# Rescheduling the hand-over from the first feed-forward pass to attention: RoPE steps, batch 1 layer-norm, and early batch 1 transposes

A Trainium2 kernel in raw Bass, reviewed for correctness before it was run.

## The reference

~~~python
import numpy as np
import jax
import jax.numpy as jnp
def _softmax(x, axis=-1):
    return jax.nn.softmax(x, axis=axis)
def _gelu(x):
    return jax.nn.gelu(x, approximate=True)
def _silu(x):
    return jax.nn.silu(x)
def _sigmoid(x):
    return jax.nn.sigmoid(x)
def _layernorm(x, axis=-1, eps=1e-05):
    m = jnp.mean(x, axis=axis, keepdims=True)
    v = jnp.var(x, axis=axis, keepdims=True)
    return (x - m) / jnp.sqrt(v + eps)
def _scatter_add(tgt, idx, src, axis=0):
    return tgt.at[idx].add(src)
def _segment_sum(src, seg, n):
    return jax.ops.segment_sum(src, seg, n)
kernel_name = 'mk_macaron_d1_jaxref_r8_12f43a'
def setup_inputs(seed: int=0):
    np.random.seed(seed)
    _w = jnp.asarray
    def _L0_attn_setup():
        import jax, jax.numpy as jnp
        import numpy as np
        def _rope_cos_sin(m, d, dtype=jnp.float32):
            i = jnp.arange(d // 2, dtype=dtype)
            theta = jnp.power(jnp.asarray(10000.0, dtype), -2.0 * (i - 1.0) / d)
            pos = jnp.arange(m, dtype=dtype)
            ang = pos[:, None] * theta[None, :]
            return (jnp.cos(ang), jnp.sin(ang))
        def _rotate(t, cos, sin):
            te = t[..., 0::2]
            to = t[..., 1::2]
            re = te * cos + to * sin
            ro = -te * sin + to * cos
            return jnp.stack((re, ro), axis=-1).reshape(t.shape)
        key = jax.random.key(seed)
        k1, k2, k3, k4 = jax.random.split(key, 4)
        b, m, d = (4, 256, 128)
        scale = 1.0 / np.sqrt(d)
        return {'x': jax.random.normal(k1, (b, m, d), dtype=jnp.float32), 'w_q': jax.random.normal(k2, (d, d), dtype=jnp.float32) * scale, 'w_k': jax.random.normal(k3, (d, d), dtype=jnp.float32) * scale, 'w_v': jax.random.normal(k4, (d, d), dtype=jnp.float32) * scale}
    _L0_attn_in = _L0_attn_setup()
    def _L0_ffn_setup():
        import jax, jax.numpy as jnp
        import numpy as np
        from jax import lax
        DIM = 128
        INTER = 64
        N_EXPERTS = 16
        TOPK = 4
        ROUTE_SCALE = 2.5
        VOCAB = 4000
        def _silu_and_mul(gu):
            gate, up = jnp.split(gu, 2, axis=-1)
            return jax.nn.silu(gate) * up
        key = jax.random.key(seed)
        ks = jax.random.split(key, 8)
        x = jax.random.normal(ks[0], (2, 64, DIM), dtype=jnp.float32)
        input_ids = jax.random.randint(ks[1], (2, 64), 0, VOCAB)
        s = 0.02
        gate_w = jax.random.normal(ks[2], (N_EXPERTS, DIM), dtype=jnp.float32) * s
        gate_b = jax.random.normal(ks[3], (N_EXPERTS,), dtype=jnp.float32) * s
        w13 = jax.random.normal(ks[4], (N_EXPERTS, 2 * INTER, DIM), dtype=jnp.float32) * s
        w2 = jax.random.normal(ks[5], (N_EXPERTS, DIM, INTER), dtype=jnp.float32) * s
        w13_s = jax.random.normal(ks[6], (2 * INTER, DIM), dtype=jnp.float32) * s
        w2_s = jax.random.normal(ks[7], (DIM, INTER), dtype=jnp.float32) * s
        return {'x': x, 'input_ids': input_ids, 'gate_w': gate_w, 'gate_b': gate_b, 'w13': w13, 'w2': w2, 'w13_s': w13_s, 'w2_s': w2_s}
    _L0_ffn_in = _L0_ffn_setup()
    _d = {'L0_attn_x': _L0_attn_in['x'], 'L0_attn_w_q': _L0_attn_in['w_q'], 'L0_attn_w_k': _L0_attn_in['w_k'], 'L0_attn_w_v': _L0_attn_in['w_v'], 'L0_ffn_input_ids': _L0_ffn_in['input_ids'], 'L0_ffn_gate_w': _L0_ffn_in['gate_w'], 'L0_ffn_gate_b': _L0_ffn_in['gate_b'], 'L0_ffn_w13': _L0_ffn_in['w13'], 'L0_ffn_w2': _L0_ffn_in['w2'], 'L0_ffn_w13_s': _L0_ffn_in['w13_s'], 'L0_ffn_w2_s': _L0_ffn_in['w2_s']}
    _x0 = _d['L0_attn_x']
    _d['L0_attn_x'] = jax.random.normal(jax.random.fold_in(jax.random.key(seed), 1), (8, 1024, 128), dtype=_x0.dtype)
    del _x0
    return _d
def reference(L0_attn_x, L0_attn_w_q, L0_attn_w_k, L0_attn_w_v, L0_ffn_input_ids, L0_ffn_gate_w, L0_ffn_gate_b, L0_ffn_w13, L0_ffn_w2, L0_ffn_w13_s, L0_ffn_w2_s):
    def _L0_attn_ref(x, w_q, w_k, w_v):
        import jax, jax.numpy as jnp
        import numpy as np
        def _rope_cos_sin(m, d, dtype=jnp.float32):
            i = jnp.arange(d // 2, dtype=dtype)
            theta = jnp.power(jnp.asarray(10000.0, dtype), -2.0 * (i - 1.0) / d)
            pos = jnp.arange(m, dtype=dtype)
            ang = pos[:, None] * theta[None, :]
            return (jnp.cos(ang), jnp.sin(ang))
        def _rotate(t, cos, sin):
            te = t[..., 0::2]
            to = t[..., 1::2]
            re = te * cos + to * sin
            ro = -te * sin + to * cos
            return jnp.stack((re, ro), axis=-1).reshape(t.shape)
        b, m, d = x.shape
        q = jnp.einsum('bmd,ed->bme', x, w_q)
        k = jnp.einsum('bmd,ed->bme', x, w_k)
        v = jnp.einsum('bmd,ed->bme', x, w_v)
        cos, sin = _rope_cos_sin(m, d, x.dtype)
        q_rot = _rotate(q, cos, sin)
        k_rot = _rotate(k, cos, sin)
        scores = jnp.einsum('bqd,bkd->bqk', q_rot, k_rot) / jnp.sqrt(jnp.asarray(d, x.dtype))
        causal = jnp.tril(jnp.ones((m, m), dtype=bool))
        scores = jnp.where(causal[None], scores, jnp.asarray(-jnp.inf, scores.dtype))
        attn = jax.nn.softmax(scores, axis=-1)
        return jnp.einsum('bqk,bkd->bqd', attn, v)
    def _L0_ffn_ref(x, input_ids, gate_w, gate_b, w13, w2, w13_s, w2_s):
        import jax, jax.numpy as jnp
        import numpy as np
        from jax import lax
        DIM = 128
        INTER = 64
        N_EXPERTS = 16
        TOPK = 4
        ROUTE_SCALE = 2.5
        VOCAB = 4000
        def _silu_and_mul(gu):
            gate, up = jnp.split(gu, 2, axis=-1)
            return jax.nn.silu(gate) * up
        B, S, D = x.shape
        xt = x.reshape(-1, D)
        T = xt.shape[0]
        scores = jax.nn.sigmoid(xt.astype(jnp.float32) @ gate_w.T)
        biased = scores + gate_b
        _, idx = lax.top_k(biased, TOPK)
        w = jnp.take_along_axis(scores, idx, axis=-1)
        w = w / jnp.sum(w, axis=-1, keepdims=True)
        w = w * ROUTE_SCALE
        comb = jnp.zeros((T, N_EXPERTS), jnp.float32)
        comb = comb.at[jnp.arange(T)[:, None], idx].add(w)
        comb = comb.astype(x.dtype)
        def expert_body(y, args):
            w13_e, w2_e, c_e = args
            h = _silu_and_mul(xt @ w13_e.T)
            return (y + c_e[:, None] * (h @ w2_e.T), None)
        y, _ = lax.scan(expert_body, jnp.zeros_like(xt), (w13, w2, comb.T))
        y = y + _silu_and_mul(xt @ w13_s.T) @ w2_s.T
        return y.astype(x.dtype).reshape(B, S, D)
    x = L0_attn_x
    x = x + 0.5 * _L0_ffn_ref(_layernorm(x, axis=-1), L0_ffn_input_ids, L0_ffn_gate_w, L0_ffn_gate_b, L0_ffn_w13, L0_ffn_w2, L0_ffn_w13_s, L0_ffn_w2_s)
    x = x + _L0_attn_ref(_layernorm(x, axis=-1), L0_attn_w_q, L0_attn_w_k, L0_attn_w_v)
    x = x + 0.5 * _L0_ffn_ref(_layernorm(x, axis=-1), L0_ffn_input_ids, L0_ffn_gate_w, L0_ffn_gate_b, L0_ffn_w13, L0_ffn_w2, L0_ffn_w13_s, L0_ffn_w2_s)
    return x
_drawn_inputs = setup_inputs
def setup_inputs(seed=0):
    import zlib
    import numpy as np
    out = dict(_drawn_inputs(seed))
    spreads = {}
    factors = {'L0_ffn_gate_w': 8.0,
     'L0_ffn_gate_b': 8.0,
     'L0_ffn_w13': 8.0,
     'L0_ffn_w2': 8.0,
     'L0_ffn_w13_s': 8.0,
     'L0_ffn_w2_s': 8.0}
    for name, (base, spread) in spreads.items():
        noise = np.random.default_rng([zlib.crc32(name.encode()), seed]).standard_normal(out[name].shape)
        drawn = base * np.exp(spread * noise) if base else spread * noise
        out[name] = jnp.asarray(drawn.astype(out[name].dtype))
    for name, factor in factors.items():
        out[name] = (out[name] * factor).astype(out[name].dtype)
    return out
~~~

## The kernel before

This version passed the check below.

Parts that the change does not touch are left out, as marked.

~~~python
from contextlib import ExitStack
import numpy as np
import concourse.bass as bass
from concourse import mybir
P = 128
B, M, D = 8, 1024, 128
INTER, NEXP, TOPK = 64, 16, 4
ROUTE_SCALE = 2.5
EPS = 1e-5
TILE = 512
NB = TILE // P
TILES = B * M // TILE
PAIRS = NEXP * INTER // P
UNITS = PAIRS + 1
QB = M // P
SCORE_SCALE = float(1.0 / np.sqrt(np.float32(D)))
MASKED = -3.0e38
SENTINEL, TAKEN = -3.0e38, 3.0e38
TINY = 1.0e-30
ROUTE = 13
PT_CHUNKS = 12
F32 = mybir.dt.float32
F32R = mybir.dt.float32r
ALU = mybir.AluOpType
ACT = mybir.ActivationFunctionType
AX_X = mybir.AxisListType.X
G_BANK, U_BANK, YT_BANK, Y_BANK, T_BANK = (0, 1), (2, 3), 4, (5, 6), 7
PT_BANK, O_BANK, M_BANK = 4, 6, (5, 7)
STEP_ITEMS = [[("xnT", 0), ("xnT", 1)], [("qkv", 0), ("qkv", 1), ("qkv", 2)], [("qkv", 3), ("qkv", 4), ("qkT", 0)],
              [("qkv", 5), ("qkT", 1)], [("qkv", 6), ("qkv", 7), ("probT", 4)],
              [("qkT", 2), ("probT", 5)], [("qkT", 3), ("probT", 6)], [("probT", 7)]]
SLOTS = [item for step in STEP_ITEMS for item in step]
FIRST_STEPS = [[("qkv", 0), ("xnT", 1)], [], [("qkv", 1), ("qkv", 2)], [], [("qkv", 3), ("qkv", 4)],
               [("qkT", 0)], [("qkv", 5)], [("qkv", 6), ("qkT", 1)], [("qkv", 7)]]
FIRST_BANK = {("xnT", 0): 7, ("qkv", 0): 4, ("xnT", 1): 7, ("qkv", 1): 4, ("qkv", 2): 7, ("qkv", 3): 5, ("qkv", 4): 7,
              ("qkT", 0): 5, ("qkv", 5): 7, ("qkv", 6): 5, ("qkT", 1): 7, ("qkv", 7): 5, ("qkT", 2): 7, ("qkT", 3): 5}
SIN_STEPS = [[], [0], [], [1], [2], [3], [4], [5], [6]]
XN_STEPS = [[], [], [], [], [0, 1, 2], [3], [4, 5], [6, 7], []]
XNT_STEP = 6
def m_bank(item, prologue=False):
    return FIRST_BANK[item] if prologue else M_BANK[SLOTS.index(item) % 2]
def step_items(step):
    items = STEP_ITEMS[step]
    at = items.index(("probT", step)) if step >= NB else 1
    return items[:at], [item for item in items[at:] if item[0] != "probT"]
ROPE_BUFS = 4
LAG = 3
EARLY = 2
COMB_LOADS = 4
def macaron(nc, x, w13T, w2T, wqkvT, gwT, gate_b, ident_d, mask_d, cos_d, sin_d, comb_d, out):
    x_v = x.rearrange("b (n p) d -> p (b n) d", p=P)
    out_v = out.rearrange("b (n p) d -> p (b n) d", p=P)
    with ExitStack() as ctx:
        def sb(name, shape, dt=F32):
            return ctx.enter_context(nc.sbuf_tensor(name, shape, dt))
        def sem(name):
            return ctx.enter_context(nc.semaphore(name))
        bank = ctx.enter_context(nc.psum_tensor("bank", [P, 8, 512], F32))
        X = sb("X", [P, (B + 1) * QB, D])
# ... lines 60 to 69 left out
        mask = sb("mask", [P, P], F32R)
        ident_r = sb("ident_r", [P, P], F32R)
        cos = sb("cos", [P, QB, 2, D])
        sin = sb("sin", [P, QB, 2, D])
        neg_half = sb("neg_half", [P, QB])
        stats = sb("stats", [P, QB, 6])
        mv = sb("mv", [P, QB, 2])
        var_eps = sb("var_eps", [P, QB])
        rstd = sb("rstd", [P, QB])
        neg_one = sb("neg_one", [P, QB])
        neg_mean = sb("neg_mean", [P, QB])
        neg_shift = sb("neg_shift", [P, QB])
        xn = sb("xn", [P, QB, D])
        xh = [sb(f"xh{q}", [P, TILE], F32R) for q in range(3)]
        xl = [sb(f"xl{q}", [P, TILE], F32R) for q in range(3)]
        xh_half, xl_half = (xh[2], xh[0]), (xl[2], xl[0])
        def route_scratch(at, width):
            return bank[:, T_BANK, at:at + NB * width].rearrange("p (n e) -> p n e", n=NB)
        logit0 = route_scratch(128, NEXP)
        gsilu = route_scratch(192, NEXP)
        score = route_scratch(256, NEXP)
        wsel = route_scratch(320, NEXP)
        top8 = route_scratch(384, 8)
        away0 = sb("away0", [P, NB, NEXP])
        logit = sb("logit", [P, NB, NEXP])
# ... lines 95 to 200 left out
        early = slice(0, 2 * EARLY), slice(2 * EARLY, 2 * UNITS - 1)
        def wait(eng, s, n):
            if not isinstance(n, int) or n > 0:
                eng.wait_ge(s, n)
# ... lines 205 to 259 left out
        def _(pool):
            nc.gpsimd.memset(neg_half[:], -0.5).then_inc(consts_set, 1)
            nc.gpsimd.memset(neg_one[:], -1.0).then_inc(consts_set, 1)
            nc.gpsimd.memset(take[:], SENTINEL).then_inc(consts_set, 1)
            nc.gpsimd.memset(biased[:], SENTINEL).then_inc(consts_set, 1)
            nc.gpsimd.memset(comb[:], 0.0).then_inc(consts_set, 1)
            nc.gpsimd.memset(X[:, B * QB:, :], 0.0).then_inc(consts_set, 1)
            pool.wait_ge(consts_set, 2)
            def low_half(lo, f, hi, done):
                nc.gpsimd.tensor_tensor(lo, f, hi.bitcast(F32), ALU.subtract).then_inc(done, 1)
            def ffn_rstd(T):
                pool.wait_ge(var_done, ln_count(T))
                nc.gpsimd.tensor_tensor(neg_mean[:, 0:NB], mv[:, 0:NB, 0], neg_one[:, 0:NB], ALU.mult).then_inc(neg_mean_done, 1)
                nc.gpsimd.tensor_tensor(rstd[:, 0:NB], var_eps[:, 0:NB], neg_half[:, 0:NB],
                                        ALU.pow).then_inc(rstd_done, 1)
                pool.wait_ge(neg_mean_done, ln_count(T))
                pool.wait_ge(rstd_done, ln_count(T))
                nc.gpsimd.tensor_tensor(neg_shift[:, 0:NB], neg_mean[:, 0:NB], rstd[:, 0:NB], ALU.mult).then_inc(neg_shift_done, 1)
            def ffn_tile(T, q, last=False, first_batch=None):
                for j in range(UNITS):
# ... lines 280 to 282 left out
                            rope_sin(0, 0, n)
                    if j == 0:
                        wait(pool, h_lo_done, UNITS * T)
                    elif j == PAIRS:
                        pool.wait_ge(h_lo_done, UNITS * T + j)
                        if last and first_batch is not None:
                            pool.wait_ge(rope_s_done, QB - 1)
                    pool.wait_ge(h_hi_done, UNITS * T + j + 1)
                    if j < PAIRS:
                        low_half(h_l[k][:], h[g], h_h[k][:], h_lo_done)
                    else:
                        low_half(h_h[k][INTER:P, :], h[g][0:INTER, :], h_h[k][0:INTER, :], h_lo_done)
                    if j == 2 and first_batch is not None:
                        attn_shift(first_batch)
                    elif j == 2 and not last:
                        ffn_rstd(T + 2)
            def ffn(base):
                ffn_rstd(base)
                ffn_rstd(base + 1)
                if base == 0:
                    pool.wait_ge(w13_hi[1], 1)
                    low_half(w13_l[:, early[1], :], w13_f[:, early[1], :], w13_h[:, early[1], :], w13_split[1])
                    pool.wait_ge(w2_hi, 1)
                    low_half(w2_l[:], w2_f, w2_h[:], w2_split)
                ffn_tile(base, 0)
                if base == 0:
                    pool.wait_ge(h_lo_done, UNITS)
                    pool.wait_ge(wqkv_hi, 1)
                    low_half(wqkv_l[:], wqkv_f, wqkv_h[:], wqkv_split)
                first = base == 0
# ... lines 313 to 315 left out
                if first:
                    ffn_tile(TILES - 3, 1)
                    ffn_tile(TILES - 2, 0, False, 0)
                    pool.wait_ge(attn_loaded, 16 * 4)
                    ffn_tile(TILES - 1, 1, True, 1)
                    pool.wait_ge(h_lo_done, UNITS * TILES)
                    rope_sin(0, 0, QB - 1)
                else:
                    ffn_tile(base + TILES - 1, 1, True)
                pool.wait_ge(h_lo_done, UNITS * (base + TILES))
            def attn_rstd(b):
                pool.wait_ge(a_var_done, b + 1)
                nc.gpsimd.tensor_tensor(rstd[:], var_eps[:], neg_half[:], ALU.pow).then_inc(a_rstd_done, 1)
            def attn_shift(b):
                pool.wait_ge(a_var_done, b + 1)
                wait(pool, a_xn_done, 2 * b)
                nc.gpsimd.tensor_tensor(neg_mean[:], mv[:, :, 0], neg_one[:], ALU.mult).then_inc(a_neg_mean_done, 1)
                nc.gpsimd.tensor_tensor(rstd[:], var_eps[:], neg_half[:], ALU.pow).then_inc(a_rstd_done, 1)
                pool.wait_ge(a_neg_mean_done, b + 1)
                pool.wait_ge(a_rstd_done, b + 1)
                nc.gpsimd.tensor_tensor(neg_shift[:], neg_mean[:], rstd[:], ALU.mult).then_inc(a_neg_shift_done, 1)
            def rope_sin(b, p, n):
                s = n % ROPE_BUFS
                pool.wait_ge(qkv_done, QB * b + n + 1)
                wait(pool, rot_done, QB * b + n - ROPE_BUFS + 1)
                src = qkv[p][:, n, 0:2 * D].rearrange("p (w i e) -> p w i e", w=2, e=2)[:, :, :, ::-1]
                nc.gpsimd.tensor_tensor(rope_s[s][:].rearrange("p w (i e) -> p w i e", e=2), src,
                                        sin[:, n, :, :].rearrange("p w (i e) -> p w i e", e=2),
                                        ALU.mult).then_inc(rope_s_done, 1)
            def attn_prep(b, p):
                for n in range(QB):
                    rope_sin(b, p, n)
                    if n == QB - 1:
# ... lines 349 to 356 left out
        def _(act):
            def copy(dst, src):
                return nc.scalar.activation(dst, src, ACT.Copy)
            def ffn_xn(T, Tx, n):
                if n == 0:
                    act.wait_ge(neg_shift_done, ln_count(T))
                    wait(act, xnT_ready, T)
                ins = nc.scalar.activation(xn[:, n, :], X[:, bass.ds(NB * Tx + n, 1), :].rearrange("p a d -> p (a d)"),
                                           ACT.Identity, bias=neg_shift[:, n:n + 1], scale=rstd[:, n:n + 1])
# ... lines 366 to 373 left out
            def ffn_combT(T, q):
                act.wait_ge(combT_ready, T + 1)
                wait(act, comb_written, 16 * (T - 1))
                copy(combT[q][:], bank[0:NEXP * NB, T_BANK, 0:P]).then_inc(combT_done, 1)
            def ffn_silu(T, q, j):
# ... lines 379 to 382 left out
                else:
                    wait(act, h_done, UNITS * T)
                    nc.scalar.activation(silu[0:INTER, :], bank[0:INTER, G_BANK[g], :], ACT.Silu).then_inc(silu_done, 1)
            def ffn_h_hi(T, q, j):
                rows = P if j < PAIRS else INTER
                act.wait_ge(h_done, UNITS * T + j + 1)
                wait(act, down_done, UNITS * T + j - 2)
                copy(h_h[j % 3][0:rows, :], h[(q + j) % 2][0:rows, :]).then_inc(h_hi_done, 1)
            def ffn_yT(T, q):
                act.wait_ge(down_done, UNITS * (T + 1))
                wait(act, y_ready, T)
                copy(yT, bank[:, Y_BANK[q], :]).then_inc(yT_done, 1)
            def attn_xn(b, n):
                act.wait_ge(a_neg_shift_done, b + 1)
                if b == 0:
                    act.wait_ge(xnT_ready, TILES)
                else:
                    act.wait_ge(a_xnT_ready, 2 * (b - 1) + n // NB + 1)
                ins = nc.scalar.activation(xn[:, n, :], X[:, QB * b + n, :], ACT.Identity, bias=neg_shift[:, n:n + 1],
                                           scale=rstd[:, n:n + 1])
                if n % NB == NB - 1:
                    ins.then_inc(a_xn_done, 1)
            def ffn_tile(T, Tx, q, first, last, first_batch=None):
                for j in range(UNITS):
                    if j == 0 and not last:
                        ffn_xh(T + 1, 1 - q)
                    if j == 6 and not last:
                        ffn_combT(T + 1, 1 - q)
                    ffn_silu(T, q, j)
                    if j >= 1:
                        ffn_h_hi(T, q, j - 1)
                    elif not first:
# ... lines 415 to 432 left out
            def ffn(base):
# ... lines 434 to 455 left out
                    copy(ident_r[:], ident[:]).then_inc(consts_rounded, 1)
                with act.Fori(0, TILES // 2 - (2 if start else 1)) as k:
                    ffn_tile(base + 2 * k + 1, 2 * k + 1, 1, False, False)
                    ffn_tile(base + 2 * k + 2, 2 * k + 2, 0, False, False)
                T = base + TILES - 1
                if start:
                    ffn_tile(T - 2, T - 2, 1, False, False)
                    ffn_tile(T - 1, T - 1, 0, False, False, 0)
                ffn_tile(T, TILES - 1, 1, False, True, 1 if start else None)
                ffn_h_hi(T, 1, UNITS - 1)
                if start:
                    attn_item(("qkv", 7), 0, 0, True)
                    attn_exp(0, 0, 0)
                    attn_item(("qkT", 2), 0, 0, True)
                ffn_yT(T, 1)
            def attn_item(item, b, p, prologue=False):
                kind, n = item
                m = m_bank(item, prologue)
                if kind == "xnT":
                    act.wait_ge(a_xnT_ready, 2 * b + n + 1)
                    copy(xh_half[n][:], bank[:, m, :]).then_inc(a_xh_done, 1)
                elif kind == "qkv":
                    act.wait_ge(qkv_ready, QB * b + n + 1)
                    copy(qkv[p][:, n, :], bank[:, m, 0:3 * D]).then_inc(qkv_done, 1)
                else:
                    act.wait_ge(qkT_ready, QB // 2 * b + n + 1)
                    copy(qkT_h[p][:, :, 2 * P * n:2 * P * (n + 1)],
                         bank[:, m, :].rearrange("p (w c) -> p w c", w=2)).then_inc(qkT_h_done, 1)
            def attn_exp(b, p, i):
# ... lines 485 to 488 left out
                else:
                    wait(act, probT_ready, PT_CHUNKS * (b - 1) + chunk_index(QB - 2 + i, 1) + 1)
                nc.scalar.activation(prob[s][:, 0:w],
                                     bank[:, 2 * s:2 * s + 2, :].rearrange("p a c -> p (a c)")[:, 0:w],
                                     ACT.Exp, bias=negmax[s][:],
                                     accum_out=rowsum[p][:, i:i + 1]).then_inc(exp_done, 1)
            def attn_probT(b, i, c, last):
# ... lines 496 to 500 left out
                elif c == 0:
                    wait(act, pv_ready, QB * (b - 1) + QB - 1 + i)
                copy(probT[s][:, 4 * c:4 * c + blocks, :].rearrange("p a c -> p (a c)"),
                     bank[:, probT_bank(i, c, last), 0:blocks * P]).then_inc(probT_done, 1)
            def ffn_prep(i):
                T = TILES
                if i == 1:
                    act.wait_ge(a_xn_done, 2 * (B + 1))
                    for n in range(NB):
                        ffn_xn(T, 0, n)
# ... lines 511 to 547 left out
        def _(dve):
# ... lines 549 to 554 left out
            def ln_mean_var(blocks, count, mv_sem, var_sem):
# ... lines 556 to 558 left out
                dve.wait_ge(mv_sem, count)
                nc.vector.tensor_scalar_add(var_eps[:, 0:blocks], mv[:, 0:blocks, 1], EPS).then_inc(var_sem, 1)
            def ln_apply(blocks, first_block, done, at=0):
                for n in range(at, at + blocks):
# ... lines 563 to 573 left out
            def ffn_away0(T):
                dve.wait_ge(route_step, ROUTE * T + 1)
                nc.vector.tensor_scalar(away0[:], logit0, 0.0, 4 * TINY, ALU.is_ge, ALU.mult).then_inc(route_step, 1)
            def ffn_logit(T):
                dve.wait_ge(route_step, ROUTE * T + 2)
# ... lines 579 to 616 left out
            def ffn_comb(T):
                dve.wait_ge(route_step, ROUTE * T + 12)
                wait(dve, combT_ready, T)
                nc.vector.scalar_tensor_tensor(comb[:, 0:NEXP, :].rearrange("p e n -> p n e"), wsel, ROUTE_SCALE,
                                               rsum[:].rearrange("p (n e) -> p n e", e=1).to_broadcast([P, NB, NEXP]),
                                               ALU.mult, ALU.mult).then_inc(route_step, 1)
            def ffn_weighted(T, q, j):
                dve.wait_ge(silu_done, UNITS * T + j + 1)
                dve.wait_ge(comb_loaded[j * COMB_LOADS // PAIRS], 32 * (T + 1))
                nc.vector.tensor_tensor(weighted[j % 2], bank[:, G_BANK[(q + j) % 2], :], comb_b[q][:, j, :], ALU.mult).then_inc(weighted_done, 1)
            def ffn_h(T, q, j):
                g = (q + j) % 2
                wait(dve, h_lo_done, UNITS * T + j - 1)
                if j < PAIRS:
                    dve.wait_ge(weighted_done, PAIRS * T + j + 1)
                    dve.wait_ge(up_ready, PAIRS * T + j + 1)
                    nc.vector.tensor_tensor(h[g], weighted[j % 2], bank[:, U_BANK[j % 2], :], ALU.mult).then_inc(h_done, 1)
                else:
                    dve.wait_ge(silu_done, UNITS * T + j + 1)
                    nc.vector.tensor_tensor(h[g][0:INTER, :], silu[0:INTER, :], bank[INTER:P, G_BANK[g], :],
                                            ALU.mult).then_inc(h_done, 1)
            def ffn_stats(T, Tx, n):
                ins = nc.vector.bn_stats(stats[:, n, :], X[:, bass.ds(NB * Tx + n, 1), :].rearrange("p a d -> p (a d)"))
# ... lines 640 to 647 left out
            def ffn_var(T):
                dve.wait_ge(mv_done, ln_count(T))
                nc.vector.tensor_scalar_add(var_eps[:, 0:NB], mv[:, 0:NB, 1], EPS).then_inc(var_done, 1)
            def residual(T, Tx):
                dve.wait_ge(y_ready, T + 1)
                xt = X[:, tile_blocks(Tx), :]
                nc.vector.scalar_tensor_tensor(xt, bank[:, YT_BANK, :].rearrange("p (n d) -> p n d", n=NB), 0.5, xt,
                                               ALU.mult, ALU.add).then_inc(x_done, 1)
            def ffn_tile(T, Tx, q, first, last, first_batch=None):
                N, L, Lx = T + 1, T + 2, Tx + 2
# ... lines 658 to 705 left out
                ffn_rsum(N)
                ffn_comb(N)
                for j in range(NB, PAIRS - 1):
                    ffn_weighted(T, q, j)
                    ffn_h(T, q, j)
                    if first_batch == 0 and j >= PAIRS - 3:
                        attn_ln(1, j - (PAIRS - 3))
                ffn_weighted(T, q, PAIRS - 1)
                if not first:
                    residual(T - 1, Tx - 1)
                ffn_h(T, q, PAIRS - 1)
                if first_batch == 0:
                    attn_item(("xnT", 0), 0, 0, True)
                ffn_h(T, q, PAIRS)
            def ffn_start():
                dve.wait_ge(x_loaded[0], 16)
                for n in range(NB):
                    ffn_stats(0, 0, n)
                ffn_stats_wait(0)
                ffn_mv(0)
                ffn_var(0)
                dve.wait_ge(gw_hi, 1)
                low_half(gw_hl[:, NEXP:2 * NEXP], gw_f[:], gw_hl[:, 0:NEXP], gw_split)
                dve.wait_ge(w13_hi[0], 1)
                low_half(w13_l[:, early[0], :], w13_f[:, early[0], :], w13_h[:, early[0], :], w13_split[0])
# ... lines 731 to 757 left out
            def ffn(base):
# ... lines 759 to 761 left out
                ffn_tile(base, 0, 0, True, False)
                if start:
                    dve.wait_ge(x_loaded[2], 16)
                with dve.Fori(0, TILES // 2 - (2 if start else 1)) as k:
                    ffn_tile(base + 2 * k + 1, 2 * k + 1, 1, False, False)
                    ffn_tile(base + 2 * k + 2, 2 * k + 2, 0, False, False)
                if start:
                    ffn_tile(TILES - 3, TILES - 3, 1, False, False)
                    ffn_tile(TILES - 2, TILES - 2, 0, False, False, 0)
                    dve.wait_ge(attn_loaded, 16 * 4)
                ffn_tile(base + TILES - 1, TILES - 1, 1, False, True, 1 if start else None)
                if start:
                    attn_item(("qkv", 7), 0, 0, True)
                    attn_max(0, 0)
                    attn_item(("qkT", 2), 0, 0, True)
                residual(base + TILES - 1, TILES - 1)
            def rope_add(b, n):
                s = n % ROPE_BUFS
                dve.wait_ge(rope_c_done, QB * b + n + 1)
                dve.wait_ge(rope_s_done, QB * b + n + 1)
                wait(dve, qkT_ready, QB // 2 * b + (n - ROPE_BUFS) // 2 + 1)
                nc.vector.tensor_tensor(rot[s][:], rope_c[s][:], rope_s[s][:], ALU.add).then_inc(rot_done, 1)
            def attn_item(item, b, p, prologue=False):
                kind, n = item
                m = m_bank(item, prologue)
                if kind == "xnT":
                    dve.wait_ge(a_xh_done, 2 * b + n + 1)
                    nc.vector.tensor_tensor(xl_half[n][:], bank[:, m, :], xh_half[n][:].bitcast(F32),
                                            ALU.subtract).then_inc(a_xl_done, 1)
                elif kind == "qkv":
                    s = n % ROPE_BUFS
                    dve.wait_ge(qkv_done, QB * b + n + 1)
                    nc.vector.tensor_tensor(rope_c[s][:], qkv[p][:, n, 0:2 * D].rearrange("p (w d) -> p w d", w=2),
                                            cos[:, n, :, :], ALU.mult).then_inc(rope_c_done, 1)
                    if n >= 1:
                        rope_add(b, n - 1)
                else:
                    if n == QB // 2 - 2:
                        rope_add(b, QB - 1)
                    dve.wait_ge(qkT_h_done, QB // 2 * b + n + 1)
                    cols = slice(2 * P * n, 2 * P * (n + 1))
                    nc.vector.tensor_tensor(qkT_l[p][:, :, cols], bank[:, m, :].rearrange("p (w c) -> p w c", w=2),
                                            qkT_h[p][:, :, cols].bitcast(F32), ALU.subtract).then_inc(qkT_l_done, 1)
            def attn_max(b, i):
                s, w = i % 2, (i + 1) * P
                wait(dve, exp_done, QB * b + i - 1)
                dve.wait_ge(scores_ready, QB * b + i + 1)
                nc.vector.reduce_max(negmax[s][:], bank[:, 2 * s:2 * s + 2, :].rearrange("p a c -> p (a c)")[:, 0:w],
                                     AX_X, negate=True).then_inc(negmax_done, 1)
            def attn_rrow(b, p, i):
                dve.wait_ge(exp_done, QB * b + i + 1)
                nc.vector.reciprocal(rrow[p][:, i:i + 1], rowsum[p][:, i:i + 1]).then_inc(rrow_done, 1)
            def attn_residual(b, p, i):
# ... lines 815 to 817 left out
                nc.vector.scalar_tensor_tensor(xb, bank[:, O_BANK, 0:D], rrow[p][:, i:i + 1], xb,
                                               ALU.mult, ALU.add).then_inc(attn_done, 1)
            def attn_stats(b):
                dve.wait_ge(a_stats_done, 2 * b + 2)
            def attn_ln(b, part):
                if part < 2:
                    ln_stats(NB, QB * b + NB * part, a_stats_done, NB * part)
                elif part == 2:
                    ln_mean_var(QB, b + 1, a_mv_done, a_var_done)
                else:
                    half = part - 3
                    dve.wait_ge(a_rstd_done, b + 1)
                    wait(dve, a_xnT_ready, 2 * (b - 1) + half + 1)
                    ln_apply(NB, QB * b + NB * half, a_xn_done, NB * half)
            def ffn_prep(i):
                T = TILES
# ... lines 834 to 846 left out
                    ffn_mv(T + 1)
                    ffn_away0(T)
                    ffn_var(T + 1)
                    ffn_logit(T)
                    ffn_recip(T)
                elif i == 5:
                    ffn_score(T)
                    ffn_bias(T)
                    ffn_top4(T)
                elif i == 6:
                    ffn_weights(T)
            def attn_start(j):
                if j == 1:
                    dve.wait_ge(a_xn_done, 2)
                    attn_stats(1)
                    attn_ln(1, 2)
                for item in FIRST_STEPS[j - 1] if j else []:
                    attn_item(item, 0, 0, True)
            def attn_batch(b, p, first, last):
                for i in range(QB):
                    if i == 5 and not last:
                        attn_stats(b + 2)
                    if i + 1 < QB:
                        attn_max(b, i + 1)
                    elif not last:
                        attn_max(b + 1, 0)
                    if last and i == 0:
                        ffn_prep(i)
                    if i >= 1:
                        attn_residual(b, p, i - 1)
                    elif not first:
                        attn_residual(b - 1, 1 - p, QB - 1)
                    attn_rrow(b, p, i)
                    if last and i >= 1:
                        ffn_prep(i)
                    elif not last:
                        for item in sum(step_items(i), []):
                            attn_item(item, b + 1, 1 - p)
                        if i >= 3:
                            attn_ln(b + 2, i - 3)
            ffn(0)
            attn_item(("qkT", 3), 0, 0, True)
            attn_batch(0, 0, True, False)
            with dve.Fori(0, B // 2 - 1) as k:
                attn_batch(2 * k + 1, 1, False, False)
                attn_batch(2 * k + 2, 0, False, False)
            attn_batch(B - 1, 1, False, True)
            attn_residual(B - 1, 1, QB - 1)
            ffn(TILES)
        @block.tensor
        def _(pe):
            def mm(dst, lhsT, rhs, start, stop):
                return nc.tensor.matmul(dst, lhsT, rhs, start=start, stop=stop)
            def mm3(dst, lh, ll, rh, rl, start=True, stop=True):
# ... lines 901 to 903 left out
            def ffn_xnT(T):
                pe.wait_ge(xn_done, ln_count(T))
                wait(pe, combT_done, T)
                for n in range(NB):
                    ins = nc.tensor.transpose(bank[:, T_BANK, n * P:(n + 1) * P], xn[:, n, :], ident[:])
# ... lines 909 to 920 left out
            def ffn_y(T):
                pe.wait_ge(yT_done, T + 1)
                wait(pe, x_done, T)
                for n in range(NB):
                    ins = nc.tensor.transpose(bank[:, YT_BANK, n * P:(n + 1) * P], yT[:, n * P:(n + 1) * P], ident[:])
                ins.then_inc(y_ready, 1)
            def ffn_up(T, q, j, T_next):
                g, c = (q + j) % 2, j % 2
                if j == 1:
                    wait(pe, h_done, UNITS * T)
                elif j == 0:
                    wait(pe, weighted_done, PAIRS * T)
                else:
                    pe.wait_ge(weighted_done, PAIRS * T + j - 1)
                mm3(bank[:, G_BANK[g], :], w13_h[:, 2 * j, :], w13_l[:, 2 * j, :], xh[q][:], xl[q][:]).then_inc(gate_ready, 1)
                if j == 1 and T_next is not None:
                    ffn_logits(T_next, 1 - q)
                if j < PAIRS:
                    if j >= 2:
                        pe.wait_ge(h_done, UNITS * T + j - 1)
                    else:
                        wait(pe, h_done, UNITS * (T - 1) + PAIRS - 1 + j)
                    mm3(bank[:, U_BANK[c], :], w13_h[:, 2 * j + 1, :], w13_l[:, 2 * j + 1, :],
                        xh[q][:], xl[q][:]).then_inc(up_ready, 1)
            def ffn_down(T, q, j):
                pe.wait_ge(h_lo_done, UNITS * T + j + 1)
                if j == 0:
                    wait(pe, yT_done, T - 1)
                Y, k = bank[:, Y_BANK[q], :], j % 3
                if j < PAIRS:
# ... lines 951 to 956 left out
                ins.then_inc(down_done, 1)
            def ffn_tile(T, q, first, last, start, first_batch=None):
                if not start and not last:
                    ffn_xnT(T + 1)
                for j in range(UNITS):
# ... lines 962 to 974 left out
                    if j == 4 and not first:
                        if first_batch == 1:
                            pe.wait_ge(qkv_done, 2)
                        ffn_y(T - 1)
                    if first_batch == 0 and j == XNT_STEP:
# ... lines 980 to 983 left out
            def ffn(base):
# ... lines 985 to 995 left out
                T = base + TILES - 1
# ... lines 997 to 1000 left out
                    ffn_tile(T - 1, 0, False, False, False, 0)
                ffn_tile(T, 1, False, True, False, 1 if start else None)
                for j in range(UNITS - LAG, UNITS):
                    if start and j == UNITS - 1:
                        pe.wait_ge(weighted_done, PAIRS * TILES)
                        attn_scores(0, 0, 0)
                        attn_item(("qkT", 2), 0, 0, True)
                    ffn_down(T, 1, j)
                if start:
                    pe.wait_ge(h_done, UNITS * TILES)
                    attn_scores(0, 0, 1)
                    attn_item(("qkT", 3), 0, 0, True)
                ffn_y(T)
            def bank_free(item):
                used = list(FIRST_BANK)
                before = [i for i in used[:used.index(item)] if FIRST_BANK[i] == FIRST_BANK[item]]
                if not before:
                    if FIRST_BANK[item] == T_BANK:
                        pe.wait_ge(combT_done, TILES)
                    elif FIRST_BANK[item] == YT_BANK:
                        pe.wait_ge(x_done, TILES - 2)
                    else:
                        pe.wait_ge(yT_done, TILES - 1)
                    return
                kind, n = before[-1]
                if kind == "xnT":
                    pe.wait_ge(a_xl_done, n + 1)
                elif kind == "qkv":
                    pe.wait_ge(qkv_done, n + 1)
                else:
                    pe.wait_ge(qkT_l_done, n + 1)
            def attn_item(item, b, p, prologue=False):
                kind, n = item
                m = m_bank(item, prologue)
                if prologue:
                    bank_free(item)
                else:
# ... lines 1038 to 1044 left out
                    elif kind2 == "qkv":
                        wait(pe, qkv_done, QB * row + n2 + 1)
                    elif kind2 == "qkT":
                        wait(pe, qkT_l_done, QB // 2 * row + n2 + 1)
                    else:
                        wait(pe, probT_done, PT_CHUNKS * (row - 1) + chunk_index(n2, 1) + 1)
                if kind == "xnT":
                    pe.wait_ge(a_xn_done, 2 * b + n + 1)
                    for a in range(NB):
                        ins = nc.tensor.transpose(bank[:, m, a * P:(a + 1) * P], xn[:, NB * n + a, :], ident[:])
# ... lines 1055 to 1066 left out
            def attn_scores(b, p, i):
                s = i % 2
                pe.wait_ge(qkT_l_done, QB // 2 * b + i // 2 + 1)
                wait(pe, exp_done, QB * b + i - 1)
                qs = slice(i * P, (i + 1) * P)
                for c in range(1 + i // 4):
# ... lines 1073 to 1080 left out
            def attn_probT(b, i, c, last):
# ... lines 1082 to 1084 left out
                if c == 0:
                    wait(pe, probT_done, PT_CHUNKS * (b if i else b - 1) + chunk_index((i - 1) % QB, 0) + 1)
                elif last:
                    if i > NB:
                        pe.wait_ge(probT_done, PT_CHUNKS * b + chunk_index(i - 1, 1) + 1)
                else:
                    kind2, n2 = SLOTS[SLOTS.index(("probT", i)) - 2]
                    if kind2 == "qkv":
                        pe.wait_ge(qkv_done, QB * (b + 1) + n2 + 1)
                    elif kind2 == "qkT":
                        pe.wait_ge(qkT_l_done, QB // 2 * (b + 1) + n2 + 1)
# ... lines 1096 to 1102 left out
            def attn_pv(b, p, i):
                s = i % 2
                wait(pe, attn_done, QB * b + i)
                for kb in range(i + 1):
                    if kb % 4 == 0:
# ... lines 1108 to 1110 left out
            def ffn_prep(i):
                T = TILES
# ... lines 1113 to 1115 left out
                elif i == 4:
                    ffn_logits(T, 0)
                elif i == 7:
                    ffn_combT(T)
            def attn_batch(b, p, first, last):
                for i in range(QB):
                    if first and i == 0:
                        pe.wait_ge(x_done, TILES)
                    elif i + 1 < QB:
                        attn_scores(b, p, i + 1)
                    elif not last:
                        attn_scores(b + 1, 1 - p, 0)
                    before, after = ([], []) if last else step_items(i)
                    if i == 0:
                        for item in before:
                            attn_item(item, b + 1, 1 - p)
                    if i >= 1:
                        attn_pv(b, p, i - 1)
                    elif not first:
                        attn_pv(b - 1, 1 - p, QB - 1)
                    if last:
                        ffn_prep(i)
                    attn_probT(b, i, 0, last)
                    if i >= 1:
                        for item in before:
# ... lines 1141 to 1168 left out
def kernel(**inputs):
# ... lines 1170 to 1181 left out
    arrays = {
        "x": a["L0_attn_x"], "w13T": w13T, "w2T": w2T, "wqkvT": wqkvT, "gwT": a["L0_ffn_gate_w"].T,
        "gate_b": np.tile(a["L0_ffn_gate_b"].reshape(1, NEXP), (P, 1)),
# ... lines 1185 to 1188 left out
    args = [nc.dram_tensor(k, v.shape, mybir.dt.from_np(v.dtype), kind="ExternalInput").ap() for k, v in arrays.items()]
    args.append(nc.dram_tensor("comb_rows", (2, NEXP, TILE), F32, kind="Internal").ap())
    args.append(nc.dram_tensor("out_x", (B, M, D), F32, kind="ExternalOutput").ap())
# ... lines 1192 to 1195 left out
~~~

## The change

The change fills idle slots around the last tiles of the first FFN. Batch 1's mean, variance and shift are computed one tile earlier into their own `rstd_1` and `neg_shift_1`, so its normalised rows can be written sooner. The cosine products and RoPE additions of batch 0 get separate step tables, so the vector engine does not wait on GpSimd. The vector engine finishes `qkT` 3 before the last residual, and the tensor engine transposes batch 1's `xn` before `ffn_y(T)` instead of at the start of `attn_batch(0)`.

~~~diff
--- before.py
+++ after.py
@@ -34,9 +34,11 @@
                [("qkT", 0)], [("qkv", 5)], [("qkv", 6), ("qkT", 1)], [("qkv", 7)]]
 FIRST_BANK = {("xnT", 0): 7, ("qkv", 0): 4, ("xnT", 1): 7, ("qkv", 1): 4, ("qkv", 2): 7, ("qkv", 3): 5, ("qkv", 4): 7,
               ("qkT", 0): 5, ("qkv", 5): 7, ("qkv", 6): 5, ("qkT", 1): 7, ("qkv", 7): 5, ("qkT", 2): 7, ("qkT", 3): 5}
 SIN_STEPS = [[], [0], [], [1], [2], [3], [4], [5], [6]]
-XN_STEPS = [[], [], [], [], [0, 1, 2], [3], [4, 5], [6, 7], []]
+COS_STEPS = [[], [0], [], [1, 2], [], [3, 4], [], [5], [6]]
+ADD_STEPS = [[], [], [0], [], [1], [2], [3], [4], [5]]
+XN_STEPS = [[], [], [0, 1], [2], [3, 4], [5], [6], [7], []]
 XNT_STEP = 6
 def m_bank(item, prologue=False):
     return FIRST_BANK[item] if prologue else M_BANK[SLOTS.index(item) % 2]
 def step_items(step):
@@ -78,8 +80,10 @@
         rstd = sb("rstd", [P, QB])
         neg_one = sb("neg_one", [P, QB])
         neg_mean = sb("neg_mean", [P, QB])
         neg_shift = sb("neg_shift", [P, QB])
+        rstd_1 = sb("rstd_1", [P, QB])
+        neg_shift_1 = sb("neg_shift_1", [P, QB])
         xn = sb("xn", [P, QB, D])
         xh = [sb(f"xh{q}", [P, TILE], F32R) for q in range(3)]
         xl = [sb(f"xl{q}", [P, TILE], F32R) for q in range(3)]
         xh_half, xl_half = (xh[2], xh[0]), (xl[2], xl[0])
@@ -291,10 +295,12 @@
                     if j < PAIRS:
                         low_half(h_l[k][:], h[g], h_h[k][:], h_lo_done)
                     else:
                         low_half(h_h[k][INTER:P, :], h[g][0:INTER, :], h_h[k][0:INTER, :], h_lo_done)
-                    if j == 2 and first_batch is not None:
-                        attn_shift(first_batch)
+                    if j == 2 and first_batch == 0:
+                        attn_shift(0, rstd, neg_shift)
+                    elif j == PAIRS and first_batch == 0:
+                        attn_shift(1, rstd_1, neg_shift_1)
                     elif j == 2 and not last:
                         ffn_rstd(T + 2)
             def ffn(base):
                 ffn_rstd(base)
@@ -325,16 +331,15 @@
                 pool.wait_ge(h_lo_done, UNITS * (base + TILES))
             def attn_rstd(b):
                 pool.wait_ge(a_var_done, b + 1)
                 nc.gpsimd.tensor_tensor(rstd[:], var_eps[:], neg_half[:], ALU.pow).then_inc(a_rstd_done, 1)
-            def attn_shift(b):
+            def attn_shift(b, root, shift):
                 pool.wait_ge(a_var_done, b + 1)
-                wait(pool, a_xn_done, 2 * b)
                 nc.gpsimd.tensor_tensor(neg_mean[:], mv[:, :, 0], neg_one[:], ALU.mult).then_inc(a_neg_mean_done, 1)
-                nc.gpsimd.tensor_tensor(rstd[:], var_eps[:], neg_half[:], ALU.pow).then_inc(a_rstd_done, 1)
+                nc.gpsimd.tensor_tensor(root[:], var_eps[:], neg_half[:], ALU.pow).then_inc(a_rstd_done, 1)
                 pool.wait_ge(a_neg_mean_done, b + 1)
                 pool.wait_ge(a_rstd_done, b + 1)
-                nc.gpsimd.tensor_tensor(neg_shift[:], neg_mean[:], rstd[:], ALU.mult).then_inc(a_neg_shift_done, 1)
+                nc.gpsimd.tensor_tensor(shift[:], neg_mean[:], root[:], ALU.mult).then_inc(a_neg_shift_done, 1)
             def rope_sin(b, p, n):
                 s = n % ROPE_BUFS
                 pool.wait_ge(qkv_done, QB * b + n + 1)
                 wait(pool, rot_done, QB * b + n - ROPE_BUFS + 1)
@@ -397,10 +402,11 @@
                 if b == 0:
                     act.wait_ge(xnT_ready, TILES)
                 else:
                     act.wait_ge(a_xnT_ready, 2 * (b - 1) + n // NB + 1)
-                ins = nc.scalar.activation(xn[:, n, :], X[:, QB * b + n, :], ACT.Identity, bias=neg_shift[:, n:n + 1],
-                                           scale=rstd[:, n:n + 1])
+                root, shift = (rstd, neg_shift) if b == 0 else (rstd_1, neg_shift_1)
+                ins = nc.scalar.activation(xn[:, n, :], X[:, QB * b + n, :], ACT.Identity, bias=shift[:, n:n + 1],
+                                           scale=root[:, n:n + 1])
                 if n % NB == NB - 1:
                     ins.then_inc(a_xn_done, 1)
             def ffn_tile(T, Tx, q, first, last, first_batch=None):
                 for j in range(UNITS):
@@ -464,10 +470,10 @@
                 ffn_tile(T, TILES - 1, 1, False, True, 1 if start else None)
                 ffn_h_hi(T, 1, UNITS - 1)
                 if start:
                     attn_item(("qkv", 7), 0, 0, True)
+                    attn_item(("qkT", 2), 0, 0, True)
                     attn_exp(0, 0, 0)
-                    attn_item(("qkT", 2), 0, 0, True)
                 ffn_yT(T, 1)
             def attn_item(item, b, p, prologue=False):
                 kind, n = item
                 m = m_bank(item, prologue)
@@ -714,8 +720,11 @@
                 if not first:
                     residual(T - 1, Tx - 1)
                 ffn_h(T, q, PAIRS - 1)
                 if first_batch == 0:
+                    dve.wait_ge(a_neg_shift_done, 1)
+                    attn_stats(1)
+                    attn_ln(1, 2)
                     attn_item(("xnT", 0), 0, 0, True)
                 ffn_h(T, q, PAIRS)
             def ffn_start():
                 dve.wait_ge(x_loaded[0], 16)
@@ -770,12 +779,20 @@
                     ffn_tile(TILES - 2, TILES - 2, 0, False, False, 0)
                     dve.wait_ge(attn_loaded, 16 * 4)
                 ffn_tile(base + TILES - 1, TILES - 1, 1, False, True, 1 if start else None)
                 if start:
-                    attn_item(("qkv", 7), 0, 0, True)
+                    rope_cos(0, 0, QB - 1)
+                    rope_add(0, QB - 2)
                     attn_max(0, 0)
+                    rope_add(0, QB - 1)
                     attn_item(("qkT", 2), 0, 0, True)
+                    attn_item(("qkT", 3), 0, 0, True)
                 residual(base + TILES - 1, TILES - 1)
+            def rope_cos(b, p, n):
+                s = n % ROPE_BUFS
+                dve.wait_ge(qkv_done, QB * b + n + 1)
+                nc.vector.tensor_tensor(rope_c[s][:], qkv[p][:, n, 0:2 * D].rearrange("p (w d) -> p w d", w=2),
+                                        cos[:, n, :, :], ALU.mult).then_inc(rope_c_done, 1)
             def rope_add(b, n):
                 s = n % ROPE_BUFS
                 dve.wait_ge(rope_c_done, QB * b + n + 1)
                 dve.wait_ge(rope_s_done, QB * b + n + 1)
@@ -788,16 +805,13 @@
                     dve.wait_ge(a_xh_done, 2 * b + n + 1)
                     nc.vector.tensor_tensor(xl_half[n][:], bank[:, m, :], xh_half[n][:].bitcast(F32),
                                             ALU.subtract).then_inc(a_xl_done, 1)
                 elif kind == "qkv":
-                    s = n % ROPE_BUFS
-                    dve.wait_ge(qkv_done, QB * b + n + 1)
-                    nc.vector.tensor_tensor(rope_c[s][:], qkv[p][:, n, 0:2 * D].rearrange("p (w d) -> p w d", w=2),
-                                            cos[:, n, :, :], ALU.mult).then_inc(rope_c_done, 1)
+                    rope_cos(b, p, n)
                     if n >= 1:
                         rope_add(b, n - 1)
                 else:
-                    if n == QB // 2 - 2:
+                    if n == QB // 2 - 2 and not prologue:
                         rope_add(b, QB - 1)
                     dve.wait_ge(qkT_h_done, QB // 2 * b + n + 1)
                     cols = slice(2 * P * n, 2 * P * (n + 1))
                     nc.vector.tensor_tensor(qkT_l[p][:, :, cols], bank[:, m, :].rearrange("p (w c) -> p w c", w=2),
@@ -855,14 +869,15 @@
                     ffn_top4(T)
                 elif i == 6:
                     ffn_weights(T)
             def attn_start(j):
-                if j == 1:
-                    dve.wait_ge(a_xn_done, 2)
-                    attn_stats(1)
-                    attn_ln(1, 2)
+                for n in COS_STEPS[j]:
+                    rope_cos(0, 0, n)
+                for n in ADD_STEPS[j]:
+                    rope_add(0, n)
                 for item in FIRST_STEPS[j - 1] if j else []:
-                    attn_item(item, 0, 0, True)
+                    if item[0] != "qkv":
+                        attn_item(item, 0, 0, True)
             def attn_batch(b, p, first, last):
                 for i in range(QB):
                     if i == 5 and not last:
                         attn_stats(b + 2)
@@ -884,9 +899,8 @@
                             attn_item(item, b + 1, 1 - p)
                         if i >= 3:
                             attn_ln(b + 2, i - 3)
             ffn(0)
-            attn_item(("qkT", 3), 0, 0, True)
             attn_batch(0, 0, True, False)
             with dve.Fori(0, B // 2 - 1) as k:
                 attn_batch(2 * k + 1, 1, False, False)
                 attn_batch(2 * k + 2, 0, False, False)
@@ -1009,8 +1023,11 @@
                 if start:
                     pe.wait_ge(h_done, UNITS * TILES)
                     attn_scores(0, 0, 1)
                     attn_item(("qkT", 3), 0, 0, True)
+                if start:
+                    for item in STEP_ITEMS[0]:
+                        attn_item(item, 1, 1)
                 ffn_y(T)
             def bank_free(item):
                 used = list(FIRST_BANK)
                 before = [i for i in used[:used.index(item)] if FIRST_BANK[i] == FIRST_BANK[item]]
@@ -1124,9 +1141,9 @@
                     elif i + 1 < QB:
                         attn_scores(b, p, i + 1)
                     elif not last:
                         attn_scores(b + 1, 1 - p, 0)
-                    before, after = ([], []) if last else step_items(i)
+                    before, after = ([], []) if last or first and i == 0 else step_items(i)
                     if i == 0:
                         for item in before:
                             attn_item(item, b + 1, 1 - p)
                     if i >= 1:
~~~

## The check

The check is the build for the chip, then a run in the instruction-level simulator with its race detector on. The run must end, and the outputs must be finite and agree with the reference within bounds. The ways it can end:

A. it passes
B. a data race: two accesses to the same memory (SBUF, PSUM or DRAM) that nothing orders, a PSUM bank conflict among them
C. a semaphore race: a wait that different increments can meet, or an increment or clear that is not ordered with a wait and can change what the wait sees
D. deadlock or hang: instructions wait on each other for ever, whether the build finds the cycle, the simulator stops, or the run times out
E. NaN or inf turns up in an output or on the way
F. wrong values: finite, but they differ from the reference by more than the check allows
G. a read of memory that was never written or still holds another tile's data, or an access out of bounds
H. the build refuses the kernel: no space, an operand or instruction that the hardware rules do not allow, or a check of the builder such as low-precision accumulation
I. the chip stops the program with an error

## The review, before the run

**Banks 5 and 7, early batch 1 transposes (least trusted).** PE now runs `attn_item(item, 1, 1)` for both `xnT` items before `ffn_y(T)`, so `x_done >= TILES` no longer precedes them. The last users are `qkT` 3 in bank 5 and `qkT` 2 in bank 7, each read by ACT and then DVE.

The visible `probT` branch gives no protection here. With row 0 its count is at most -12 + 12 = 0, so `wait` emits nothing.

In the old version `x_done` did not cover bank 5 either, because DVE ran `qkT` 3 after the residual. That version passed the race detector, so a `qkT_l_done` wait must exist. The seven omitted lines ahead of `elif kind2 == "qkv"` have room for one. A wait for 4 on the first item also covers bank 7, through PE order. If the wait sat between `ffn(0)` and `attn_batch` instead, this would be a race.

**Cycle check on that move.**
- PE `xnT` needs DVE `qkT` 3, which now precedes `residual`.
- DVE `qkT` 3 needs the ACT copy, which appears to follow `ffn_yT(T, 1)`. That needs `down_done` from PE work already issued and `y_ready >= T`, which is the previous tile.
- PE `qkT` 3 needs `rot_done` 8, from `rope_add(0, QB - 1)`. That needs Pool's `rope_sin` 7, which waits for the last `h_lo_done`, for `qkv_done` 8 and for `rot_done` 4.
- Nothing in this chain needs `ffn_y(T)`, so there is no cycle. The `x_done` wait still precedes `probT` in bank 4.

**`mv` and `var_eps`.** DVE overwrites them for batch 1 after `dve.wait_ge(a_neg_shift_done, 1)`. Pool issues that shift only after waiting for `a_neg_mean_done` and `a_rstd_done`, so both reads are finished. `attn_stats(1)` waits for 4, and parts 0 and 1 ran at j = 5 and 6.

**`rstd` and `neg_shift`.** The removed `a_xn_done` wait on Pool protected ACT's batch 0 reads. Batch 1 now writes separate buffers. The next writer of `rstd` is `attn_rstd(2)`, far behind ACT's `qkv_done` increments, which follow `attn_xn(0)` in ACT order. `rstd_1` and `neg_shift_1` are fully written before `a_neg_shift_done` reaches 2 and are never rewritten.

**Pool placement.** `attn_shift(1)` runs after `low_half` at j = 8 of tile 14. It needs ACT's `h_hi` at j = 0 of tile 15 and a DVE increment made before `ffn_h(PAIRS)`. ACT first waits for it at j = 2, so there is no loop. `a_rstd_done` still counts 1, 2, 3.

**`XN_STEPS`.** All of 0..7 appear once, and blocks 3 and 7 raise `a_xn_done` to 3 and 4. Block 4 at j = 4 needs `a_xnT_ready` 2, which PE gives from `FIRST_STEPS[0]`.

**RoPE counts.** The cosine steps are 0..6 plus 7 at the end. The adds are 0..5, then 6 and 7. The `not prologue` guard prevents a second add of 7.
- `rope_c` slots: cos 4, 5, 6 and 7 come after adds 0, 1, 2 and 3 (steps 5/2, 7/4, 8/5, end/6).
- Add n follows Pool's sine n: add 0 at 2 after 1, add 1 at 4 after 3, add 2 at 5 after 4, add 3 at 6 after 5.
- Sines 4 to 7 need `rot_done` 1 to 4, all reached by DVE step 6.
- PE `qkT` 0 and `qkT` 1 need `rot_done` 2 and 4, reached at steps 4 and 6. Adds 4 to 7 still wait for `qkT_ready`.

**ACT swap.** `qkT` 2 before `attn_exp(0, 0, 0)` is safe. PE issues `qkT` 2 without waiting for that exp, and DVE's max does not need the `qkT` copy.

**xh/xl reuse.** ACT overwrites the halves after `a_xnT_ready` 3, behind every batch 0 `qkv` matmul in PE order. The Trainium skill's TensorE page says matmuls complete in program order.

**Consumers and build.** PE skips step 0 items only for `first and i == 0`. ACT and DVE still consume each once, so totals match. The two new tiles cost 64 bytes per partition. Arithmetic is unchanged.

Chances: A 0.86, B 0.05, C 0.01, D 0.04, E 0.005, F 0.015, G 0.005, H 0.01, I 0.005.

Forecast: A

## The result

The version failed with a data race.

~~~text
RaceCondition: Serialization hazard (Pool instruction with Q7 core 0 writing SBUF partitions 64-79 then Pool instruction with Q7 core 4 writing SBUF partitions 64-79): the earlier instruction is Pool instruction #200 and engine Pool is only synchronized with Pool instructions through #199 when the current instruction issues; two Q7 cores both reading, or both writing, the same 16 SBUF partitions at the same time can corrupt data and hang the Pool engine (seen on trn2 hardware). Make the Pool engine wait for the earlier instruction's completion before it issues the current one.
Earlier instruction:
I-441 :  PL TensorTensor wait:S[h_hi_done]>=135 out=[dt.float32r@h_h2_set+32768:[[512, 64], [1, 512]]] in=[dt.float32@probT0_set:[[1024, 64], [1, 512]], dt.float32@h_h2_set:[[512, 64], [1, 512]]] op=AluOpType.subtract  update:S[h_lo_done]++1
Current instruction:
I-443 :  PL TensorTensor wait:S[a_var_done]>=2 out=[dt.float32@neg_mean_set:[[8, 128], [1, 8]]] in=[dt.float32@mv_set:[[16, 128], [2, 8]], dt.float32@neg_one_set:[[8, 128], [1, 8]]] op=AluOpType.mult  update:S[a_neg_mean_done]++1
~~~

## The repair

A later version passed the same check. Against the failing version:

~~~diff
--- before.py
+++ after.py
@@ -283,28 +283,30 @@
                 for j in range(UNITS):
                     g, k = (q + j) % 2, j % 3
                     if last and first_batch is not None:
                         for n in SIN_STEPS[j]:
                             rope_sin(0, 0, n)
                     if j == 0:
                         wait(pool, h_lo_done, UNITS * T)
                     elif j == PAIRS:
                         pool.wait_ge(h_lo_done, UNITS * T + j)
-                        if last and first_batch is not None:
+                        if first_batch == 0:
+                            pool.wait_ge(a_neg_shift_done, 2)
+                        elif first_batch == 1:
                             pool.wait_ge(rope_s_done, QB - 1)
                     pool.wait_ge(h_hi_done, UNITS * T + j + 1)
                     if j < PAIRS:
                         low_half(h_l[k][:], h[g], h_h[k][:], h_lo_done)
                     else:
                         low_half(h_h[k][INTER:P, :], h[g][0:INTER, :], h_h[k][0:INTER, :], h_lo_done)
                     if j == 2 and first_batch == 0:
                         attn_shift(0, rstd, neg_shift)
-                    elif j == PAIRS and first_batch == 0:
+                    elif j == PAIRS - 1 and first_batch == 0:
                         attn_shift(1, rstd_1, neg_shift_1)
                     elif j == 2 and not last:
                         ffn_rstd(T + 2)
             def ffn(base):
                 ffn_rstd(base)
                 ffn_rstd(base + 1)
                 if base == 0:
                     pool.wait_ge(w13_hi[1], 1)
                     low_half(w13_l[:, early[1], :], w13_f[:, early[1], :], w13_h[:, early[1], :], w13_split[1])
~~~

## Which parts matter

Each of these was run through the same check:

- only the part of the repair at lines 292 to 292 (from `if last and first_batch is not None:`) of the failing version: deadlocked ("DeadlockException: Deadlock detected! / simulate(): machine quiescent with 9 timeline(s) still parked — deadlock: /   core 0 I-127: parked on SemWait { wait: SyncWait { sync_type: semaphore, id: 170, ant_name: Some("scores_ready"), wait_mode: sem_ge_imm, wait_value: Some(56), wait_reg: None }, receive_overhead_ns: 0 }")
- only the part of the repair at lines 301 to 301 (from `elif j == PAIRS and first_batch == 0:`) of the failing version: failed with a data race, as before

## Why

**The two instructions.** With `PAIRS` = 8, `UNITS` = 9 and `TILES` = 16, the first instruction's wait `h_hi_done>=135` equals `UNITS * T + j + 1` for T = 14 and j = 8. That trip belongs to `ffn_tile(TILES - 2, 0, False, 0)`, at its last unit. The unit is odd-shaped: `low_half(h_h[k][INTER:P, :], h[g][0:INTER, :], h_h[k][0:INTER, :], h_lo_done)` reads partitions 0-63 and writes partitions 64-127. The message says Q7 core 0 writes partitions 64-79 there.

The second instruction is the first product in `attn_shift(1, rstd_1, neg_shift_1)`, the one that writes `neg_mean`. It covers all 128 partitions, so core 4 writes its own 64-79.

**Why nothing separates them.** The change placed this call under `elif j == PAIRS and first_batch == 0:`, directly after the shifted write. Its only wait before that first product is `pool.wait_ge(a_var_done, b + 1)`, value 2. DVE raises that in `attn_ln(1, 2)`, before `ffn_h(T, q, PAIRS)`. The shifted write itself needs ACT's copy of that `ffn_h` result, so `a_var_done` is already 2 and the wait holds nothing back.

Pool had last waited on itself with `pool.wait_ge(h_lo_done, UNITS * T + j)` = 134, met by the j = 7 write. This agrees with "synchronized ... through #199" while the shifted write is #200. The buffers are disjoint; the clash is over partitions and the cores writing them.

Before the change both calls sat at j = 2, after a write that stays on its own partitions. After j = 8 the next Pool work sat behind a `h_lo_done` wait.

**The repair.** It has two parts, and both are needed.
- `elif j == PAIRS - 1` moves the shift ahead of the cross-partition write. Alone, it still failed with a data race. The pair is not printed. By the code, the `neg_shift_1` product is now the Pool instruction just before the shifted write, and `h_lo_done` 134 does not cover it.
- `pool.wait_ge(a_neg_shift_done, 2)` makes Pool wait for that product before the shifted write. Alone, it deadlocked. In code order the wait comes first, and the `attn_shift(1, ...)` that raises the count to 2 comes later in the same Pool trip. Pool therefore waits for its own later instruction. The printed timeline, parked on `scores_ready`, is not that wait; reading it as a consequence is inferred.

Together they complete the shift before the shifted write. The next tile's j = 0 wait, `h_lo_done` 135, guards the other side. This is real ordering, not silencing. The line `elif first_batch == 1:` keeps the old `rope_s_done` wait for the visible tile 15 call and does not bear on the fault.

A smaller alternative, not run, keeps the call at `j == PAIRS` and puts `pool.wait_ge(h_lo_done, UNITS * T + UNITS)` in front of it.

**The rest of the change.** Bank reuse, the RoPE tables and the early transposes are untouched by the repair, and the repaired version passes.

## On a chip

Probably harmful: the tool message says two Q7 cores writing the same 16 partitions at once can corrupt data and hang the Pool engine, and that this was seen on trn2 hardware. The Trainium skill's "GPSIMD Engine Reference" supports the mechanism, since consecutive Pool instructions are no barrier between cores, but the harm it records is stale reads; the write-against-write harm rests on the message alone. No chip run of this kernel is shown.

## The review in hindsight

The step that went wrong is the "Pool placement" paragraph: "`attn_shift(1)` runs after `low_half` at j = 8 of tile 14 ... so there is no loop." It found the exact pair of neighbouring instructions, then tested it only for deadlock and counts. It assumed that two Pool instructions in program order on disjoint buffers need nothing between them.

Its own remark that the needed DVE increment is "made before `ffn_h(PAIRS)`" shows the `a_var_done` wait is already met, so the second instruction can issue at once.

Three visible places gave the rule away. The j = 8 operands go from `0:INTER` to `INTER:P`, so the writing cores are not the owners of those partitions. That branch waits on Pool's own `h_lo_done` first, a wait that looks pointless on an in-order queue. Pool also waits after the shifted write: `wait(pool, h_lo_done, UNITS * T)` at j = 0, and `pool.wait_ge(h_lo_done, UNITS * TILES)` before the last `rope_sin`. In the printed code, the moved call was the one place where full-height Pool work followed a j = 8 write without such a wait.

The least-trusted place was put on PSUM banks 5 and 7. Letter B was given 0.05, for a different reason.

## What to carry to other kernels

When Pool work moves, look for neighbours whose output starts on other partitions than their input. Such an instruction needs a wait on completion or an explicit drain between it and Pool work, before and after, in which another core reads the partitions it reads or writes the partitions it writes, full-height work among it, even when the buffers are disjoint. A wait of Pool on its own semaphore can be a sign of such a rule, or of a plain data dependence, so ask what it protects before placing work beyond it. In this repair the move and the wait belong together: the wait alone deadlocked and the move alone still raced.
